# A change to a kernel

A Trainium2 kernel in Tile for eight cores. Each change is traced through the code before it is run; then its result is given, and at the end why.

## The inputs

From the reference program:

~~~python
kernel_name = 'mk_vit_tower_postln_d1_tok_img768_r4_138674'
~~~

The reference program's inputs, by name, type and shape, before any split over the cores:

~~~text
x: bfloat16 [8, 3, 512, 192]
L0_tok_freq_bands: bfloat16 [6]
L0_tok_W: bfloat16 [192, 6912]
L0_attn_w_qkv: bfloat16 [576, 192]
L0_attn_b_qkv: bfloat16 [576]
L0_attn_w_proj: bfloat16 [192, 192]
L0_attn_b_proj: bfloat16 [192]
L0_ffn_gate_w: bfloat16 [8, 192]
L0_ffn_w13: bfloat16 [8, 1024, 192]
L0_ffn_w2: bfloat16 [8, 192, 512]
L0_ffn_norm_w: bfloat16 [8, 192]
~~~

## The kernel

This version passes the check below. Parts that the changes do not touch are left out, as marked.

~~~python
from contextlib import nullcontext
import numpy as np
import concourse.bass as bass
from concourse import mybir
from concourse.kernels.custom_comms.mesh import tile_mesh_allgather_device
dt = mybir.dt
A = mybir.AluOpType
AF = mybir.ActivationFunctionType
AX = mybir.AxisListType
ET = mybir.EngineType
BF, F16, F32, I32 = dt.bfloat16, dt.float16, dt.float32, dt.int32
R8 = ("core_a", "core_b", "hbm")
ALL = [list(range(8))]
CAP = 1280.0
SLOTS = 64
SINSCALE = 6.2831845 / 65536.0
def input_shard_spec():
    return {
        "x": (R8, None, None, None),
        "L0_tok_W": (R8, None),
        "L0_ffn_w13": (R8, None, None),
        "L0_ffn_w2": (R8, None, None),
        "L0_ffn_norm_w": (R8, None),
    }
def kernel(tc, ins, outs):
    nc = tc.nc
    V, S, G, T, Y = nc.vector, nc.scalar, nc.gpsimd, nc.tensor, nc.sync
    out = outs[0]
    with tc.sbuf_pool(name="cst", bufs=1) as cst, tc.sbuf_pool(name="wk", bufs=2) as wk, \
            tc.psum_pool(name="big", bufs=2) as pbig, tc.psum_pool(name="sm", bufs=4) as psm:
        def C(shape, d, name):
            return cst.tile(shape, d, name=name)
        def W(shape, d, name, bufs=2):
            return wk.tile(shape, d, name=name, bufs=bufs)
        def SM(shape, d):
            return psm.tile(shape, d, name="sm")
        def BIG(shape=(128, 2, 512), d=F32):
            return pbig.tile(list(shape), d, name="big")
# ... lines 39 to 45 left out
        S.dma_start(out=w_r[:], in_=ins["L0_tok_W"][:, 6144:6912])
        Y.dma_start(out=x_s[:, 0:2, :], in_=xv[:, 0:2, :])
        S.dma_start(out=fqb[:], in_=ins["L0_tok_freq_bands"][:].partition_broadcast(128))
# ... lines 49 to 55 left out
        G.affine_select(out=idf[:], in_=idf[:], compare_op=A.not_equal, fill=1.0, base=0, pattern=[[-1, 128]], channel_multiplier=1)
# ... lines 57 to 82 left out
        PCS = [[0], [1, 2], [3, 4, 5]]
        mine = [C([128, 216 * len(p)], BF, f"wmine{k}") for k, p in enumerate(PCS)]
        ev = [C([128, 8, 216 * len(p)], BF, f"WT{k}") for k, p in enumerate(PCS)]
        WT = [e[:].rearrange("p r (j o) -> p r j o", o=24) for e in ev]
        WI = {i: (k, q) for k, p in enumerate(PCS) for q, i in enumerate(p)}
        dum = C([1, 1], F32, "dum")
# ... lines 89 to 107 left out
        def w_piece(pc):
            ps = SM([128, 9 * len(PCS[pc]), 24], BF)
            for q, i in enumerate(PCS[pc]):
                for s in range(2):
                    T.transpose(ps[:, 9 * q + 4 * s:9 * q + 4 * s + 4, :].rearrange("p j o -> p (j o)"), wv[:, 6 * s + i, :], idb[0:96, 0:96])
            for q, i in enumerate(PCS[pc]):
                for s in range(2):
                    T.transpose(ps[64 * s:64 * s + 64, 9 * q + 8, :], wr[:, 6 * s + i, :], idb[0:24, 0:24])
            if pc == 2:
                return lambda: V.tensor_copy(mine[pc][:], ps[:].rearrange("p j o -> p (j o)"))
            S.copy(mine[pc][:], ps[:].rearrange("p j o -> p (j o)"))
        def phase(hf, i, pool):
            hs = slice(256 * hf, 256 * hf + 256)
            ph = W([128, 9, 256], I32, "ph", 3)
            V.tensor_scalar(ph[:, 0:4, :], xT[:, 0:4, hs], fq[:, i:i + 1], None, A.mult)
            if not pool:
                V.tensor_scalar(ph[:, 4:8, :], xT[:, 0:4, hs], fq[:, i:i + 1], 16384.0, A.mult, A.add)
                V.tensor_scalar(ph[:, 8, :], xT[:, 4, hs], fq[:, i:i + 1], off[:, 0:1], A.mult, A.add)
            else:
                V.tensor_scalar(ph[:, 4:6, :], xT[:, 0:2, hs], fq[:, i:i + 1], 16384.0, A.mult, A.add)
                G.tensor_scalar(ph[:, 6:8, :], xT[:, 2:4, hs], fq[:, i:i + 1], 16384.0, A.mult, A.add)
                G.tensor_scalar(ph[:, 8, :], xT[:, 4, hs], fq[:, i:i + 1], off[:, 0:1], A.mult, A.add)
            return ph
        sins = []
        def sin(c, ph):
            ft = W([128, 9, 256], F16, "ft", 4)
            lo = ph[:].rearrange("p a b -> p (a b)").bitcast(dt.int16).rearrange("p (a b t) -> p a b t", t=2, b=256)[:, :, :, 0]
            if c == 0:
                parts = [(slice(0, 4), slice(0, 256)), (slice(4, 9), slice(0, 256))]
            elif c == 11:
                parts = [(slice(0, 9), slice(0, 128)), (slice(0, 9), slice(128, 256))]
            else:
                parts = [(slice(0, 9), slice(0, 256))]
            for a, b in parts:
                sins.append(S.activation(ft[:, a, b], lo[:, a, b], AF.Sin, scale=SINSCALE).ins)
            return ft
        def tok_mm(acc, i, ft, tts=(0, 1)):
            for tt in tts:
                for j in range(9):
                    T.matmul(acc[:, tt, :], lhsT=ft[:, j, 128 * tt:128 * tt + 128], rhs=WT[WI[i][0]][:, :, 9 * WI[i][1] + j, :],
                             start=(i == 0 and j == 0 and tt == 0), stop=(i == 5 and j == 8), skip_group_check=True)
        h16s = {}
        def h_evac(hf, acc, tts=(0, 1)):
            if hf not in h16s:
                h16s[hf] = W([128, 2, 192], F16, "h16")
            h16 = h16s[hf]
            for tt in tts:
                V.tensor_copy(h16[:, tt, :], acc[:, tt, :])
            return h16
        def h_tr(hf, h16):
            hs = slice(256 * hf, 256 * hf + 256)
            ph = SM([128, 2, 256], F16)
            for tt in range(2):
                T.transpose(ph[:, 0, 128 * tt:128 * tt + 128], h16[:, tt, 0:128], idh[:])
            for tt in range(2):
                T.transpose(ph[0:64, 1, 128 * tt:128 * tt + 128], h16[:, tt, 128:192], idh[:])
            return lambda: (V.tensor_copy(hTa[:, hs], ph[:, 0, :]), V.tensor_copy(hTb[0:64, hs], ph[0:64, 1, :]))
        def qk_mm(ps, w, qd, hs):
            hsl = slice(12 * w + 4 * qd, 12 * w + 4 * qd + 4)
            T.matmul(ps, lhsT=qwa[:, hsl, :].rearrange("p a b -> p (a b)"), rhs=hTa[:, hs], start=True, stop=False)
            T.matmul(ps, lhsT=qwb[:, hsl, :].rearrange("p a b -> p (a b)"), rhs=hTb[:, hs], start=False, stop=True)
        def qkv_qk(hf, w, q0, q1):
            hs = slice(256 * hf, 256 * hf + 256)
            ps = SM([128, q1 - q0, 256], F32)
            for qd in range(q0, q1):
                qk_mm(ps[:, qd - q0, :], w, qd, hs)
            def evac():
                if w:
                    V.tensor_copy(qkT[:, 2, q0:q1, hs], ps[:])
                else:
                    for k in range(2):
                        V.tensor_scalar(qkT[:, k, q0:q1, hs], ps[:], em[:, k:k + 1], None, A.mult)
            return evac
        def qkv_v(hf, acc):
            for tt in range(2):
                t = 2 * hf + tt
                ts = slice(128 * t, 128 * t + 128)
                ps = SM([128, 12, 17], F32)
                T.matmul(ps[:], lhsT=hTa[:, ts], rhs=qwa[:, 24:36, 0:17], start=True, stop=False)
                T.matmul(ps[:], lhsT=hTb[:, ts], rhs=qwb[:, 24:36, 0:17], start=False, stop=True)
                V.tensor_copy(Vt[:, t, :, 0:17], ps[:])
            V.tensor_copy(h32[:, 2 * hf:2 * hf + 2, :], acc[:])
        def prep_attn():
            pa = SM([128, 36, 16], BF)
            pb = SM([64, 36, 16], BF)
            for j in range(6):
                T.transpose(pa[:, 6 * j:6 * j + 6, :].rearrange("p a b -> p (a b)"), wq_s[:, j, 0:128], idb[0:96, 0:96])
                T.transpose(pb[:, 6 * j:6 * j + 6, :].rearrange("p a b -> p (a b)"), wq_s[:, j, 128:192], idb[0:96, 0:96])
            return lambda: (V.tensor_copy(qwa[:, :, 0:16], pa[:]), V.tensor_copy(qwb[0:64, :, 0:16], pb[:]))
        def prep_proj():
            pa = SM([128, 192], BF)
            pb = SM([64, 192], BF)
            for j in range(2):
                T.transpose(pa[:, 96 * j:96 * j + 96], wp_s[:, j, 0:128], idb[0:96, 0:96])
                T.transpose(pb[:, 96 * j:96 * j + 96], wp_s[:, j, 128:192], idb[0:96, 0:96])
            return lambda: (V.tensor_copy(wpa[:], pa[:]), V.tensor_copy(wpb[0:64, :], pb[:]))
        exps = []
        main = [True]
        groups = [(a, kp, hp) for a in range(2) for kp in range(2) for hp in range(6)]
        Sq, Pq, O = [], [], []
        def attn_s(a, kp, hp):
            qs = slice(256 * a, 256 * a + 256)
            Sx = BIG([128, 2, 2, 256])
            qd, k = hp // 2, hp % 2
            for kk in range(2):
                kt = 2 * kp + kk
                for j in range(2):
                    p0 = 64 * j
                    T.matmul(Sx[:, j, kk, :], lhsT=qkT[p0:p0 + 64, 2, qd, 128 * kt:128 * kt + 128],
                             rhs=qkT[p0:p0 + 64, k, qd, qs], start=True, stop=True, tile_position=(p0, 0))
            return Sx
        def attn_e(Sx):
            P = W([128, 2, 2, 256], BF, "P", 8)
            with tc.issue_after(sins[-1]) if main[0] else nullcontext():
                exps.append(S.activation(P[:].rearrange("p a b c -> p (a b c)"), Sx[:].rearrange("p a b c -> p (a b c)"), AF.Exp, scale=0.25).ins)
            return P
        def new_o():
            return SM([128, 2, 256], F32), SM([128, 256], F32)
        def attn_pv(g):
            a, kp, hp = groups[g]
            qd = hp // 2
            for kk in range(2):
                kt = 2 * kp + kk
                for j in range(4):
                    o = O[a][0][32 * j:32 * j + 32, qd, :] if qd < 2 else O[a][1][32 * j:32 * j + 32, :]
                    T.matmul(o, lhsT=Vt[:, kt, 4 * qd + j, :], rhs=Pq[g + j % 2][:, j // 2, kk, :],
                             start=(kp == 0 and kk == 0 and qd != 1), stop=(kp == 1 and kk == 1), skip_group_check=True, tile_position=(0, 32 * j))
        chunks = [(hf, i) for hf in range(2) for i in range(6)]
        idh = C([128, 128], F16, "idh")
# ... lines 237 to 239 left out
        bp_s = C([96, 2], BF, "bp_s")
        nwa = C([128, 1], BF, "nwa")
        nwb = C([128, 1], BF, "nwb")
        ltm = C([128, 8, 8], F32, "ltm")
        ones = C([128, 128], BF, "ones")
        ut = C([128, 128], BF, "ut")
        uti = C([128, 128], BF, "uti")
        iota = C([128, SLOTS], BF, "iota")
        msk = C([128, 4, 10], BF, "msk")
        def small_loads():
            Y.dma_start(out=qwb[64:65, :, 0:16], in_=ins["L0_attn_b_qkv"][:].rearrange("(a h d) -> a h d", a=1, d=16))
            Y.dma_start(out=wpb[64:65, :], in_=ins["L0_attn_b_proj"][:].unsqueeze(0))
            nwv = ins["L0_ffn_norm_w"][:, :].flatten().unsqueeze(1)
            Y.dma_start(out=g_s[:], in_=ins["L0_ffn_gate_w"][:, :])
            Y.dma_start(out=bp_s[:], in_=ins["L0_attn_b_proj"][:].rearrange("(j p) -> p j", p=96))
            Y.dma_start(out=nwa[:], in_=nwv[0:128, :])
            for k in range(2):
                Y.dma_start(out=nwb[64 * k:64 * k + 64, :], in_=nwv[128:192, :])
        def late_loads(after):
            lds = [Y.dma_start(out=w13_s[:], in_=ins["L0_ffn_w13"][:, :, :].flatten().rearrange("(m p c) -> p m c", m=8, p=128)),
                   Y.dma_start(out=w2_s[:], in_=ins["L0_ffn_w2"][:, :, :].flatten().rearrange("(j p h) -> p j h", p=96, h=512))]
            for ld in lds:
                tc.add_manual_dep(ld.ins, after.name, mybir.DependencyInfo(mybir.DependencyClass.Sync, mybir.DependencyReason.DATA), reason="after the W exchange")
            pid = Y.partition_id()
            tab = np.zeros((8, 8, 8), np.float32)
            for r in range(8):
                tab[r, :r, :] = 1.0
            ltab = nc.inline_tensor(tab.reshape(8, 64))
            Y.dma_start(out=ltm[:].rearrange("p r e -> p (r e)"), in_=ltab[bass.ds(pid, 1), :].partition_broadcast(128).rearrange("p a f -> p (a f)"))
        def late_consts():
            G.memset(ones[:], 1.0)
            G.memset(ut[:], 1.0)
            G.affine_select(out=ut[:], in_=ut[:], compare_op=A.is_gt, fill=0.0, base=0, pattern=[[1, 128]], channel_multiplier=-1)
            G.memset(uti[:], 1.0)
            G.affine_select(out=uti[:], in_=uti[:], compare_op=A.is_ge, fill=0.0, base=0, pattern=[[1, 128]], channel_multiplier=-1)
            G.iota(iota[:], pattern=[[1, SLOTS]], base=1, channel_multiplier=0, allow_small_or_imprecise_dtypes=True)
        EW1 = C([128, 8, 1536], F16, "EW1")
        EW2 = C([128, 8, 768], F16, "EW2")
        def prep_gate():
# ... lines 279 to 284 left out
            G.tensor_copy(wpx[:, :, 192], bp_s[:])
            V.tensor_reduce(gm[:], g_s[:], AX.X, A.add)
            V.tensor_scalar(gm[:], gm[:], 1.0 / 192.0, None, A.mult)
            V.tensor_scalar(gc[:], g_s[:], gm[:, 0:1], None, A.subtract)
            yield
            V.tensor_copy(gs3[:, 0, :], gc[:])
            V.tensor_tensor(gr[:], gc[:], gs3[:, 0, :], A.subtract)
            V.tensor_copy(gs3[:, 1, :], gr[:])
            V.tensor_tensor(gs3[:, 2, :], gr[:], gs3[:, 1, :], A.subtract)
            yield
            pg = SM([128, 2, 8], F32)
            T.transpose(pg[:, 0, :], gc[:, 0:128], idf[0:8, 0:8])
            T.transpose(pg[0:64, 1, :], gc[:, 128:192], idf[0:8, 0:8])
            pj = SM([96, 2, 3, 8], BF)
            for j in range(2):
                for k in range(3):
                    T.transpose(pj[:, j, k, :], gs3[:, k, 96 * j:96 * j + 96], idb[0:8, 0:8])
            yield
            gj = C([96, 2, 24], BF, "gj")
            V.tensor_copy(gj[:], pj[:].rearrange("p j k e -> p j (k e)"))
# ... lines 305 to 307 left out
            V.tensor_tensor(ghb[0:64, 8:16], pg[0:64, 1, :], ghb[0:64, 0:8], A.subtract)
            yield
            pw = SM([128, 2, 24], F32)
            for j in range(2):
                T.matmul(pw[:, 0, :], lhsT=wpx[:, j, 0:128], rhs=gj[:, j, :], start=(j == 0), stop=(j == 1), skip_group_check=True)
            for j in range(2):
                T.matmul(pw[0:65, 1, :], lhsT=wpx[:, j, 128:193], rhs=gj[:, j, :], start=False, stop=(j == 1), skip_group_check=True)
            yield
            wsum = C([128, 2, 8], F32, "wsum")
            V.tensor_reduce(wsum[:, 0, :], pw[:, 0, :].rearrange("p (k e) -> p e k", e=8), AX.X, A.add)
            V.tensor_reduce(wsum[0:65, 1, :], pw[0:65, 1, :].rearrange("p (k e) -> p e k", e=8), AX.X, A.add)
            V.tensor_copy(wga[:, 0:8], wsum[:, 0, :])
            V.tensor_copy(wgb[:, 0:8], wsum[0:65, 1, :])
            V.tensor_tensor(wga[:, 8:16], wsum[:, 0, :], wga[:, 0:8], A.subtract)
            V.tensor_tensor(wgb[:, 8:16], wsum[0:65, 1, :], wgb[:, 0:8], A.subtract)
        def prep_ffn():
            me = W([128, 2304], F16, "ft", 4)
            ps = SM([128, 8, 128], BF)
            for m in range(8):
                T.transpose(ps[:, m, :], w13_s[:, m, 0:128], idb[:])
            yield
            V.tensor_scalar(me[:, 0:1024], ps[:].rearrange("p a b -> p (a b)"), nwa[:, 0:1], None, A.mult)
            yield
            ps = SM([128, 4, 128], BF)
            for m in range(8):
                p0 = 64 * (m // 4)
                T.transpose(ps[p0:p0 + 64, m % 4, :], w13_s[:, m, 128:192], idb[:])
            yield
            V.tensor_scalar(me[:, 1024:1536], ps[:].rearrange("p a b -> p (a b)"), nwb[:, 0:1], None, A.mult)
            yield
            ps = SM([128, 4, 192], BF)
            for k in range(4):
                for j in range(2):
                    T.transpose(ps[:, k, 96 * j:96 * j + 96], w2_s[:, j, 128 * k:128 * k + 128], idb[0:96, 0:96])
            yield
            V.tensor_copy(me[:, 1536:2304], ps[:].rearrange("p a b -> p (a b)"))
            with tc.collective(replica_groups=ALL, shared_outs=[EW1[:], EW2[:]], sems=2) as cc:
                i1 = cc.remote_dma_broadcast_einops(EW1[:], me[:, 0:1536], remote_sem=cc.sems[0], repeat="R p f -> S p R f")
                i2 = cc.remote_dma_broadcast_einops(EW2[:], me[:, 1536:2304], remote_sem=cc.sems[1], repeat="R p f -> S p R f")
                cc.wait_inc(cc.sems[0], i1, acquire=[EW1[:]])
                cc.wait_inc(cc.sems[1], i2, acquire=[EW2[:]])
        def v_bound():
            V.tensor_reduce(vb[:, 0:1], Vt[:, :, :, 0:16], AX.XYZ, A.max, apply_absolute_value=True)
            V.tensor_scalar(vb[:, 0:1], vb[:, 0:1], 16.0, None, A.is_lt)
        wga = C([128, 16], F16, "wga")
        wgb = C([65, 16], F16, "wgb")
        gha = C([128, 16], F16, "gha")
        ghb = C([65, 16], F16, "ghb")
        vb = C([128, 2], F32, "vb")
        def rsqrt(v, n, name):
            ti = W([128, n], I32, name + "_i")
            y = W([128, n], F32, name + "_y")
            q = W([128, n], F32, name + "_q")
            V.tensor_scalar(ti[:], v.bitcast(I32), 1, None, A.logical_shift_right)
            V.tensor_scalar(y[:].bitcast(I32), ti[:], -1.0, 1597463007.0, A.mult, A.add)
            for _ in range(2):
                V.scalar_tensor_tensor(q[:], y[:], -0.5, y[:], A.mult, A.mult)
                V.tensor_tensor(q[:], q[:], v, A.mult)
                V.scalar_tensor_tensor(y[:], q[:], 1.5, y[:], A.add, A.mult)
            return y
        x1 = C([128, 4, 192], F32, "x1")
        wgt = C([128, 4, 8], F32, "wgt")
        z = C([128, 4, 256], F16, "z")
        zg = W([128, 2, 2, 8, 2 * SLOTS], F16, "ph", 3)
        Pm = W([128, 2, 8, 2 * SLOTS], F16, "ft", 4)
        def post_half(a):
            qs = slice(256 * a, 256 * a + 256)
            tl = slice(2 * a, 2 * a + 2)
            o16 = W([128, 2, 12, 16], F16, "o16")
            rec = W([128, 2, 12], F32, "rec")
            zs = W([128, 2, 12], F32, "zsum")
            oU = W([128, 3, 256], F16, "oU")
            V.tensor_scalar(oU[:, 0:2, :], O[a][0][:], 0.0625, None, A.mult)
            yield
            pt = SM([128, 2, 12, 32], F16)
            def norm_tr(q0, q1):
                for qt in range(2):
                    for qd in range(q0, q1):
                        T.transpose(pt[:, qt, 4 * qd:4 * qd + 4, :].rearrange("p h d -> p (h d)"), oU[:, qd, 128 * qt:128 * qt + 128], idh[:])
            def norm(q0, q1):
                hh = slice(4 * q0, 4 * q1)
                V.tensor_copy(zs[:, :, hh], pt[:, :, hh, 16])
                V.reciprocal(rec[:, :, hh], zs[:, :, hh])
                V.tensor_tensor(o16[:, :, hh, :], pt[:, :, hh, 0:16], rec[:, :, hh].unsqueeze(3).to_broadcast([128, 2, 4 * (q1 - q0), 16]), A.mult)
            norm_tr(0, 2)
            yield
            norm(0, 2)
            V.tensor_scalar(oU[:, 2, :], O[a][1][:], 0.0625, None, A.mult)
            yield
            norm_tr(2, 3)
            yield
            norm(2, 3)
            yield
            po = SM([128, 2, 256], F16)
            ov = o16[:].rearrange("p t h d -> p t (h d)")
            for qt in range(2):
                T.transpose(po[:, 0, 128 * qt:128 * qt + 128], ov[:, qt, 0:128], idh[:])
            for qt in range(2):
                T.transpose(po[0:64, 1, 128 * qt:128 * qt + 128], ov[:, qt, 128:192], idh[:])
            yield
            V.tensor_copy(oTa[:, qs], po[:, 0, :])
            V.tensor_copy(oTb[0:64, qs], po[0:64, 1, :])
            yield
            yv = W([128, 2, 192], F32, "yv")
            st = W([128, 2, 6], F32, "st")
            mv = W([128, 2, 2], F32, "mv")
            lr = W([128, 2, 8], F32, "lr")
            m8 = W([128, 2, 8], F32, "m8")
            ps = SM([128, 2, 256], F32)
            for qt in range(2):
                ts = slice(256 * a + 128 * qt, 256 * a + 128 * qt + 128)
                terms = [(oTa, wga, 16), (oTb, wgb, 16), (hTa, gha, 16), (hTb, ghb, 16)]
                for k, (l, r, n) in enumerate(terms):
                    T.matmul(ps[:, qt, 192:192 + n], lhsT=l[:, ts], rhs=r[0:l.shape[0], 0:n], start=(qt == 0 and k == 0), stop=(k == 3), skip_group_check=True)
            for qt in range(2):
                ts = slice(256 * a + 128 * qt, 256 * a + 128 * qt + 128)
                T.matmul(ps[:, qt, 0:192], lhsT=oTa[:, ts], rhs=wpa[:], start=False, stop=False, skip_group_check=True)
                T.matmul(ps[:, qt, 0:192], lhsT=oTb[:, ts], rhs=wpb[:], start=False, stop=True, skip_group_check=True)
            yield
            V.tensor_reduce(lr[:], ps[:, :, 192:208].rearrange("p q (s e) -> p q e s", e=8), AX.X, A.add)
            for qt in range(2):
                V.max(out=m8[:, qt, :], in_=lr[:, qt, :])
            V.tensor_tensor(msk[:, tl, 0:8], lr[:], m8[:, :, 1:2].to_broadcast([128, 2, 8]), A.is_ge)
            V.tensor_tensor(yv[:], ps[:, :, 0:192], h32[:, tl, :], A.add)
            for qt in range(2):
                V.bn_stats(st[:, qt, :], yv[:, qt, :])
            for qt in range(2):
                V.bn_aggr(mv[:, qt, :], st[:, qt, :])
            yield
            pq = SM([128, 2, 8], F32)
            T.matmul(pq[:], lhsT=uti[:], rhs=msk[:, tl, 0:8], start=True, stop=True)
            yield
            sl = W([128, 2, 8], BF, "sl")
            V.tensor_tensor(sl[:], pq[:], msk[:, tl, 0:8], A.mult)
            for qt in range(2):
                V.tensor_tensor(Pm[:, a, :, SLOTS * qt:SLOTS * qt + SLOTS], iota[:].unsqueeze(1).to_broadcast([128, 8, SLOTS]), sl[:, qt, :].unsqueeze(2).to_broadcast([128, 8, SLOTS]), A.is_equal)
            ve = W([128, 2, 2], F32, "ve")
            V.tensor_scalar(ve[:, 0, :], mv[:, :, 1], 1e-5, None, A.add)
            V.tensor_scalar(ve[:, 1, :], mv[:, :, 1], 1.0 + 0.25e-6, 0.25e-11, A.mult, A.add)
            rs = rsqrt(ve[:].rearrange("p a b -> p (a b)"), 4, "r1")
            for qt in range(2):
                t = 2 * a + qt
                V.tensor_scalar(z[:, t, 0:192], yv[:, qt, :], mv[:, qt, 0:1], rs[:, 2 + qt:3 + qt], A.subtract, A.mult)
                V.tensor_copy(z[:, t, 192:256], z[:, t, 128:192])
            for qt in range(2):
                t = 2 * a + qt
                G.tensor_scalar(x1[:, t, :], yv[:, qt, :], mv[:, qt, 0:1], rs[:, qt:qt + 1], A.subtract, A.mult)
            yield
            for qt in range(2):
                t = 2 * a + qt
                pgs = []
                for k in range(2):
                    pg = SM([128, 8, SLOTS], F32)
                    T.matmul(pg[:], lhsT=z[:, t, 128 * k:128 * k + 128], rhs=Pm[:, a, :, SLOTS * qt:SLOTS * qt + SLOTS], start=True, stop=True)
                    pgs.append(pg)
                yield
                V.tensor_copy(zg[:, a, 0, :, SLOTS * qt:SLOTS * qt + SLOTS], pgs[0][:])
                S.copy(zg[:, a, 1, :, SLOTS * qt:SLOTS * qt + SLOTS], pgs[1][:])
                yield
            mid = W([128, 2], F32, "mid")
            V.tensor_tensor(mid[:], m8[:, :, 0], m8[:, :, 1], A.add)
            dl = W([128, 2, 8], F32, "dl")
            V.scalar_tensor_tensor(dl[:], mid[:].unsqueeze(2).to_broadcast([128, 2, 8]), -0.5, lr[:], A.mult, A.add)
            for qt in range(2):
                S.activation(dl[:, qt, :], dl[:, qt, :], AF.Tanh, scale=rs[:, qt:qt + 1])
            V.scalar_tensor_tensor(wgt[:, tl, :], dl[:], 1.0, msk[:, tl, 0:8], A.add, A.mult)
            bz = W([128, 4], F32, "bz")
            V.tensor_reduce(bz[:, 0:1], zs[:].rearrange("p a h -> p (a h)"), AX.X, A.max)
            V.tensor_reduce(bz[:, 1:2], zs[:].rearrange("p a h -> p (a h)"), AX.X, A.min)
            V.tensor_reduce(bz[:, 2:3], sl[:].rearrange("p a e -> p (a e)"), AX.X, A.max)
            V.tensor_scalar(bz[:, 0:1], bz[:, 0:1], 3750.0, None, A.is_lt)
            V.tensor_scalar(bz[:, 1:2], bz[:, 1:2], 0.0625, None, A.is_gt)
            V.tensor_scalar(msk[:, 2 * a, 9:10], bz[:, 2:3], float(SLOTS) + 0.5, None, A.is_lt)
            V.tensor_tensor(bz[:, 0:1], bz[:, 0:1], bz[:, 1:2], A.mult)
            V.tensor_tensor(msk[:, 2 * a, 8:9], bz[:, 0:1], vb[:, 0:1], A.mult)
        cw = C([128, 4, 8], F32, "cw")
        pos = C([128, 4, 8], F32, "pos")
        bs = C([128, 8, 8], F32, "bs")
        base = C([128, 8], F32, "base")
        cwb = C([128, 4, 8], F16, "cwb")
        cnt = C([128, 10], F32, "cnt")
        fl = C([1, 2], F32, "fl")
        fli = C([1, 2], I32, "fli")
        sc1 = C([128, 4], F32, "sc1")
        allc = C([128, 8, 10], F32, "allc")
        Pw = W([128, 2, 8, 2 * SLOTS], F16, "ft", 4)
        def counts():
            pc = SM([128, 10], F32)
            for t in range(4):
                T.matmul(pc[:], lhsT=ones[:], rhs=msk[:, t, :], start=(t == 0), stop=(t == 3))
            V.tensor_copy(cnt[:], pc[:])
            tile_mesh_allgather_device(tc, allc[:], cnt[:], "R p f -> S p R f", replica_groups=ALL)
        def route():
            pp = SM([128, 8], F32)
            for t in range(4):
                T.matmul(pp[:], lhsT=ut[:], rhs=msk[:, t, 0:8], start=(t == 0), stop=(t == 3))
            V.tensor_copy(pos[:, 0, :], pp[:])
            for t in range(3):
                V.tensor_tensor(pos[:, t + 1, :], pos[:, t, :], msk[:, t, 0:8], A.add)
            yield
            if main[0]:
                V.tensor_reduce(fl[:], allc[0:1, :, 8:10].rearrange("p r e -> p e r"), AX.X, A.min)
                V.tensor_copy(fli[:], fl[:])
            V.tensor_tensor(bs[:], allc[:, :, 0:8], ltm[:], A.mult)
            V.tensor_reduce(base[:], bs[:].rearrange("p r e -> p e r"), AX.X, A.add)
            V.tensor_scalar(base[:], base[:], -1.0, CAP, A.mult, A.add)
            V.tensor_tensor(pos[:], pos[:], base[:].unsqueeze(1).to_broadcast([128, 4, 8]), A.is_lt)
            V.scalar_tensor_tensor(cw[:], pos[:], 0.5, wgt[:], A.mult, A.mult)
            V.tensor_reduce(sc1[:], cw[:], AX.X, A.add)
            V.tensor_scalar(sc1[:], sc1[:], 1.0, None, A.add)
            V.tensor_copy(cwb[:], cw[:])
            for t in range(4):
                if t % 2 == 0:
                    yield
                c = slice(SLOTS * (t % 2), SLOTS * (t % 2) + SLOTS)
                V.tensor_tensor(Pw[:, t // 2, :, c], Pm[:, t // 2, :, c], cwb[:, t, :].unsqueeze(2).to_broadcast([128, 8, SLOTS]), A.mult)
        ys = W([128, 2, 8, 192], F16, "wsag", 1)
        GU, HID = {}, {}
        def moe_up(a, e):
            wa = EW1[:, e, 0:1024].rearrange("p (m h) -> p m h", h=128)
            wb = EW1[:, e, 1024:1536].rearrange("p (m h) -> p m h", h=128)
            gu = BIG([128, 2, 4, 128])
            for j in range(4):
                for w in range(2):
                    T.matmul(gu[:, w, j, :], lhsT=wa[:, 4 * w + j, :], rhs=zg[:, a, 0, e, :], start=(j == 0), stop=False, skip_group_check=True)
            for j in range(4):
                for w in range(2):
                    T.matmul(gu[:, w, j, :], lhsT=wb[64 * w:64 * w + 64, j, :], rhs=zg[64 * w:64 * w + 64, a, 1, e, :], start=False, stop=True, skip_group_check=True)
            sg = W([128, 4, 128], F16, "sg", 3)
            with tc.issue_after(exps[-1]):
                S.activation(sg[:], gu[:, 0], AF.Silu)
            hid = W([128, 4, 128], F16, "hid", 3)
            V.tensor_tensor(hid[:], gu[:, 1], sg[:], A.mult)
            HID[a, e] = hid
        def moe_down(a, e):
            w2 = EW2[:, e, :].rearrange("p (k d) -> p k d", d=192)
            py = SM([128, 192], F32)
            for k in range(4):
                T.matmul(py[:], lhsT=HID[a, e][:, k, :], rhs=w2[:, k, :], start=(k == 0), stop=(k == 3))
            S.copy(ys[:, a, e, :], py[:])
        yo = W([128, 4, 192], F32, "wy", 1)
        PTs = {}
        def scat_prep(a):
            pt = SM([128, 8, 128], F16)
            for e in range(8):
                T.transpose(pt[:, e, :], Pw[:, a, e, :], idh[:])
            PTs[a] = W([128, 8, 128], F16, "PT")
            V.tensor_copy(PTs[a][:], pt[:])
        def final(a, dense=False):
            PT = None if dense else PTs[a]
            acc = [] if dense else [SM([128, 192], F32), SM([128, 192], F32)]
            for e in range(0 if dense else 8):
                for tt in range(2):
                    T.matmul(acc[tt][:], lhsT=PT[64 * tt:64 * tt + 64, e, :], rhs=ys[64 * tt:64 * tt + 64, a, e, :],
                             start=(e == 0), stop=(e == 7), skip_group_check=True)
            st = W([128, 2, 6], F32, "fst")
            mv = W([128, 2, 2], F32, "fmv")
            for tt in range(2):
                t = 2 * a + tt
                if not dense:
                    V.scalar_tensor_tensor(yo[:, t, :], x1[:, t, :], sc1[:, t:t + 1], acc[tt][:], A.mult, A.add)
            for tt in range(2):
                t = 2 * a + tt
                V.bn_stats(st[:, tt, :], yo[:, t, :])
            for tt in range(2):
                V.bn_aggr(mv[:, tt, :], st[:, tt, :])
            yield
            ve = W([128, 2], F32, "fve")
            V.tensor_scalar(ve[:], mv[:, :, 1], 1e-5, None, A.add)
            rs = rsqrt(ve[:], 2, "rf")
            ob = W([128, 384], BF, "ob")
            for tt in range(2):
                t = 2 * a + tt
                V.tensor_scalar(ob[:, 192 * tt:192 * tt + 192], yo[:, t, :], mv[:, tt, 0:1], rs[:, tt:tt + 1], A.subtract, A.mult)
            ag = W([128, 8, 384], BF, "ph", 3)
            tile_mesh_allgather_device(tc, ag[:], ob[:], "R p f -> S p R f", replica_groups=ALL)
            ov = out[:, :, :].rearrange("r (p t) c -> p r (t c)", t=4)
            Y.dma_start(out=ov[:, :, 384 * a:384 * a + 384], in_=ag[:])
        def run(gen, n=1):
            for _ in range(n):
                next(gen, None)
        with tc.manual_schedule(engines={ET.PE, ET.DVE, ET.Activation, ET.Pool}):
            S.activation(dum[:], dum[:], AF.Sin)
            V.memset(hTa[:], 0.0)
            pw0 = BIG()
            for k in range(7):
                T.matmul(pw0[:, k % 2, :], lhsT=hTa[:, 0:128], rhs=hTa[:], start=True, stop=True)
            G.tensor_copy(idh[:], idf[:])
            V.memset(qwa[:], 0.0)
# ... lines 597 to 601 left out
            V.memset(Vt[:], 0.0)
            V.memset(msk[:], 0.0)
            V.memset(ghb[64:65, :], 0.0)
            V.tensor_scalar(fq[:], fqb[:], 65536.0, None, A.mult)
            w_piece(0)
            x_transposes(0)
# ... lines 608 to 617 left out
            def tok_step(c):
# ... lines 619 to 644 left out
                if c == 11:
# ... lines 646 to 653 left out
                    tok_mm(accs[hf], i, fts[c], (1,))
                else:
                    tok_mm(accs[hf], i, fts[c])
                if c == 0:
# ... lines 658 to 672 left out
                if c == 10:
                    dl_["k2"] = qkv_qk(0, 1, 2, 3)
                    dl_["q2"] = qkv_qk(0, 0, 2, 3)
            with tc.collective(replica_groups=ALL, shared_outs=[e[:] for e in ev], sems=3) as cc:
                def send(k):
                    return cc.remote_dma_broadcast_einops(ev[k][:], mine[k][:], remote_sem=cc.sems[k], repeat="R p f -> S p R f")
                def recv(k, inc):
                    cc.wait_inc(cc.sems[k], inc, acquire=[ev[k][:]])
# ... lines 681 to 689 left out
            def grp(g):
                Sq.append(attn_s(*groups[g]))
                Pq.append(attn_e(Sq[g]))
# ... lines 693 to 702 left out
            grp(7)
            O.append(new_o())
            attn_pv(0)
            pf, p0, p1 = prep_ffn(), post_half(0), post_half(1)
            qe = []
            def q_pe(q0, q1):
                qe.append(qkv_qk(1, 0, q0, q1))
            def q_dve():
                qe.pop()()
            pv = {9: 2, 11: 4, 12: 6, 13: 8, 14: 10, 15: 12, 17: 14, 19: 16, 21: 18, 22: 20}
            extra = {
                8: [lambda: run(pf)],
                9: [lambda: run(pf), lambda: q_pe(0, 2)],
                10: [q_dve, lambda: run(pf)],
                11: [lambda: run(pf), lambda: run(pf)],
                12: [lambda: run(pf), lambda: q_pe(2, 3)],
                13: [q_dve],
                14: [lambda: run(p0)],
                15: [lambda: run(p0)],
                16: [lambda: run(p0)],
                17: [lambda: run(p0)],
                18: [lambda: run(p0), lambda: run(p0)],
                19: [lambda: run(p0), lambda: run(p0)],
                20: [lambda: run(p0), lambda: run(p0)],
                21: [lambda: run(p0)],
                22: [lambda: run(p0)],
                23: [lambda: run(p0), lambda: run(p1)],
            }
            for g in range(8, 24):
                grp(g)
                if g == 15:
                    O.append(new_o())
                if g in pv:
                    attn_pv(pv[g])
                for f in extra[g]:
                    f()
            attn_pv(22)
        run(p0, 2)
        for e in range(8):
            moe_up(0, e)
            run(p1, 2)
            if e == 0:
                v_bound()
                run(p0)
            if e == 7:
                run(p1, 20)
                counts()
                rt = route()
                run(rt)
            if e > 0:
                moe_down(0, e - 1)
        moe_down(0, 7)
        f0 = final(0)
        for e in range(8):
            moe_up(1, e)
            if e > 0:
                moe_down(1, e - 1)
            run(rt)
            if e == 2:
                scat_prep(0)
            if e in (4, 5):
                run(f0)
        moe_down(1, 7)
        run(f0, 9)
        scat_prep(1)
        f1 = final(1)
        run(f1, 9)
        def row_max(t):
            ts = slice(128 * t, 128 * t + 128)
            mx = W([128, 12], F32, "rec")
            nm = W([128, 12, 32], F16, "o16")
            V.memset(nm[:], 0.0)
            for hp in range(6):
                qd, k = hp // 2, hp % 2
                Sx = BIG([128, 2, 512])
                for j in range(2):
                    p0 = 64 * j
                    T.matmul(Sx[:, j, :], lhsT=qkT[p0:p0 + 64, k, qd, ts], rhs=qkT[p0:p0 + 64, 2, qd, :], start=True, stop=True, tile_position=(p0, 0))
                V.tensor_reduce(mx[:].rearrange("p (q j k) -> p q j k", j=2, k=2)[:, qd, :, k], Sx[:], AX.X, A.max)
            V.tensor_scalar(nm[:, :, 16], mx[:], -1.0 / 64.0, None, A.mult)
            pn = SM([128, 3, 128], F16)
            for qd in range(3):
                T.transpose(pn[:, qd, :], nm[:, 4 * qd:4 * qd + 4, :].rearrange("p h d -> p (h d)"), idh[:])
            for k in range(2):
                V.scalar_tensor_tensor(qkT[:, k, :, ts], pn[:], em[:, k:k + 1], qkT[:, k, :, ts], A.mult, A.add)
        def moe_dense():
            zT = W([128, 2, 512], F16, "P", 8)
# ... lines 790 to 794 left out
            for t in range(4):
                V.tensor_scalar(yo[:, t, :], x1[:, t, :], sc1[:, t:t + 1], None, A.mult)
            for e in range(8):
                wa = EW1[:, e, 0:1024].rearrange("p (m h) -> p m h", h=128)
# ... lines 799 to 801 left out
                for j in range(4):
                    gu = BIG()
                    for w in range(2):
                        T.matmul(gu[:, w, :], lhsT=wa[:, 4 * w + j, :], rhs=zT[:, 0, :], start=True, stop=False)
                    for w in range(2):
                        T.matmul(gu[:, w, :], lhsT=wb[64 * w:64 * w + 64, j, :], rhs=zT[64 * w:64 * w + 64, 1, :], start=False, stop=True)
                    sg = W([128, 512], F16, "sg", 3)
                    S.activation(sg[:], gu[:, 0, :], AF.Silu)
                    V.tensor_tensor(hid[:, j, :], gu[:, 1, :], sg[:], A.mult)
                for tp in range(2):
                    py = SM([128, 2, 192], F32)
                    for q in range(2):
                        t = 2 * tp + q
                        for k in range(4):
                            T.matmul(py[:, q, :], lhsT=hid[:, k, 128 * t:128 * t + 128], rhs=w2[:, k, :], start=(q == 0 and k == 0), stop=(k == 3), skip_group_check=True)
                    for q in range(2):
                        t = 2 * tp + q
                        V.scalar_tensor_tensor(yo[:, t, :], py[:, q, :], cw[:, t, e:e + 1], yo[:, t, :], A.mult, A.add)
        main[0] = False
        soft = nc.values_load(fli[0:1, 0:1], min_val=0, max_val=256)
        slot = nc.values_load(fli[0:1, 1:2], min_val=0, max_val=256)
        with tc.If(soft + slot < 512):
            with tc.If(soft < 256):
                for t in range(4):
                    row_max(t)
                for a in range(2):
# ... lines 828 to 832 left out
                    run(post_half(a), 20)
                counts()
                run(route(), 2)
            moe_dense()
            for a in range(2):
                run(final(a, True), 9)
~~~

## The check

Each version is built for the chip and then run in the instruction-level simulator with its race detector on. The run must end, and the outputs must be finite and agree with the reference within bounds. A version can fail by a data race, a semaphore race, a deadlock, NaN or inf, wrong values, a read of memory that it has not written, or a refusal by the build. The simulator fills memory that was never written with NaN and refuses most reads of bytes that still belong to an earlier tile. Tile gives a tile its slot at its first write; tiles of one tag take their slots in the order in which the code first writes them, while other ready work may be reordered; a deadlock over slots is found when the kernel is built.

## Change 1, to the kernel above

~~~diff
--- before.py
+++ after.py
@@ -246,6 +246,8 @@
         uti = C([128, 128], BF, "uti")
         iota = C([128, SLOTS], BF, "iota")
         msk = C([128, 4, 10], BF, "msk")
+        nhalf = C([128, 4], F32, "nhalf")
+        G.memset(nhalf[:], -0.5)
         def small_loads():
             Y.dma_start(out=qwb[64:65, :, 0:16], in_=ins["L0_attn_b_qkv"][:].rearrange("(a h d) -> a h d", a=1, d=16))
             Y.dma_start(out=wpb[64:65, :], in_=ins["L0_attn_b_proj"][:].unsqueeze(0))
@@ -355,15 +357,8 @@
         ghb = C([65, 16], F16, "ghb")
         vb = C([128, 2], F32, "vb")
         def rsqrt(v, n, name):
-            ti = W([128, n], I32, name + "_i")
             y = W([128, n], F32, name + "_y")
-            q = W([128, n], F32, name + "_q")
-            V.tensor_scalar(ti[:], v.bitcast(I32), 1, None, A.logical_shift_right)
-            V.tensor_scalar(y[:].bitcast(I32), ti[:], -1.0, 1597463007.0, A.mult, A.add)
-            for _ in range(2):
-                V.scalar_tensor_tensor(q[:], y[:], -0.5, y[:], A.mult, A.mult)
-                V.tensor_tensor(q[:], q[:], v, A.mult)
-                V.scalar_tensor_tensor(y[:], q[:], 1.5, y[:], A.add, A.mult)
+            G.tensor_tensor(y[:], v, nhalf[:, 0:n], A.pow)
             return y
         x1 = C([128, 4, 192], F32, "x1")
         wgt = C([128, 4, 8], F32, "wgt")
@@ -377,7 +372,12 @@
             rec = W([128, 2, 12], F32, "rec")
             zs = W([128, 2, 12], F32, "zsum")
             oU = W([128, 3, 256], F16, "oU")
-            V.tensor_scalar(oU[:, 0:2, :], O[a][0][:], 0.0625, None, A.mult)
+            def evac_o(dst, src):
+                if a:
+                    S.activation(dst, src, AF.Copy, scale=0.0625)
+                else:
+                    V.tensor_scalar(dst, src, 0.0625, None, A.mult)
+            evac_o(oU[:, 0:2, :], O[a][0][:])
             yield
             pt = SM([128, 2, 12, 32], F16)
             def norm_tr(q0, q1):
@@ -392,7 +392,7 @@
             norm_tr(0, 2)
             yield
             norm(0, 2)
-            V.tensor_scalar(oU[:, 2, :], O[a][1][:], 0.0625, None, A.mult)
+            evac_o(oU[:, 2, :], O[a][1][:])
             yield
             norm_tr(2, 3)
             yield
@@ -429,22 +429,22 @@
                 V.max(out=m8[:, qt, :], in_=lr[:, qt, :])
             V.tensor_tensor(msk[:, tl, 0:8], lr[:], m8[:, :, 1:2].to_broadcast([128, 2, 8]), A.is_ge)
             V.tensor_tensor(yv[:], ps[:, :, 0:192], h32[:, tl, :], A.add)
-            for qt in range(2):
-                V.bn_stats(st[:, qt, :], yv[:, qt, :])
-            for qt in range(2):
-                V.bn_aggr(mv[:, qt, :], st[:, qt, :])
             yield
             pq = SM([128, 2, 8], F32)
             T.matmul(pq[:], lhsT=uti[:], rhs=msk[:, tl, 0:8], start=True, stop=True)
             yield
+            for qt in range(2):
+                V.bn_stats(st[:, qt, :], yv[:, qt, :])
+            for qt in range(2):
+                V.bn_aggr(mv[:, qt, :], st[:, qt, :])
             sl = W([128, 2, 8], BF, "sl")
             V.tensor_tensor(sl[:], pq[:], msk[:, tl, 0:8], A.mult)
-            for qt in range(2):
-                V.tensor_tensor(Pm[:, a, :, SLOTS * qt:SLOTS * qt + SLOTS], iota[:].unsqueeze(1).to_broadcast([128, 8, SLOTS]), sl[:, qt, :].unsqueeze(2).to_broadcast([128, 8, SLOTS]), A.is_equal)
             ve = W([128, 2, 2], F32, "ve")
             V.tensor_scalar(ve[:, 0, :], mv[:, :, 1], 1e-5, None, A.add)
             V.tensor_scalar(ve[:, 1, :], mv[:, :, 1], 1.0 + 0.25e-6, 0.25e-11, A.mult, A.add)
             rs = rsqrt(ve[:].rearrange("p a b -> p (a b)"), 4, "r1")
+            for qt in range(2):
+                V.tensor_tensor(Pm[:, a, :, SLOTS * qt:SLOTS * qt + SLOTS], iota[:].unsqueeze(1).to_broadcast([128, 8, SLOTS]), sl[:, qt, :].unsqueeze(2).to_broadcast([128, 8, SLOTS]), A.is_equal)
             for qt in range(2):
                 t = 2 * a + qt
                 V.tensor_scalar(z[:, t, 0:192], yv[:, qt, :], mv[:, qt, 0:1], rs[:, 2 + qt:3 + qt], A.subtract, A.mult)
@@ -461,16 +461,12 @@
                     T.matmul(pg[:], lhsT=z[:, t, 128 * k:128 * k + 128], rhs=Pm[:, a, :, SLOTS * qt:SLOTS * qt + SLOTS], start=True, stop=True)
                     pgs.append(pg)
                 yield
-                V.tensor_copy(zg[:, a, 0, :, SLOTS * qt:SLOTS * qt + SLOTS], pgs[0][:])
+                if a:
+                    S.copy(zg[:, a, 0, :, SLOTS * qt:SLOTS * qt + SLOTS], pgs[0][:])
+                else:
+                    V.tensor_copy(zg[:, a, 0, :, SLOTS * qt:SLOTS * qt + SLOTS], pgs[0][:])
                 S.copy(zg[:, a, 1, :, SLOTS * qt:SLOTS * qt + SLOTS], pgs[1][:])
                 yield
-            mid = W([128, 2], F32, "mid")
-            V.tensor_tensor(mid[:], m8[:, :, 0], m8[:, :, 1], A.add)
-            dl = W([128, 2, 8], F32, "dl")
-            V.scalar_tensor_tensor(dl[:], mid[:].unsqueeze(2).to_broadcast([128, 2, 8]), -0.5, lr[:], A.mult, A.add)
-            for qt in range(2):
-                S.activation(dl[:, qt, :], dl[:, qt, :], AF.Tanh, scale=rs[:, qt:qt + 1])
-            V.scalar_tensor_tensor(wgt[:, tl, :], dl[:], 1.0, msk[:, tl, 0:8], A.add, A.mult)
             bz = W([128, 4], F32, "bz")
             V.tensor_reduce(bz[:, 0:1], zs[:].rearrange("p a h -> p (a h)"), AX.X, A.max)
             V.tensor_reduce(bz[:, 1:2], zs[:].rearrange("p a h -> p (a h)"), AX.X, A.min)
@@ -480,6 +476,14 @@
             V.tensor_scalar(msk[:, 2 * a, 9:10], bz[:, 2:3], float(SLOTS) + 0.5, None, A.is_lt)
             V.tensor_tensor(bz[:, 0:1], bz[:, 0:1], bz[:, 1:2], A.mult)
             V.tensor_tensor(msk[:, 2 * a, 8:9], bz[:, 0:1], vb[:, 0:1], A.mult)
+            yield
+            mid = W([128, 2], F32, "mid")
+            V.tensor_tensor(mid[:], m8[:, :, 0], m8[:, :, 1], A.add)
+            dl = W([128, 2, 8], F32, "dl")
+            V.scalar_tensor_tensor(dl[:], mid[:].unsqueeze(2).to_broadcast([128, 2, 8]), -0.5, lr[:], A.mult, A.add)
+            for qt in range(2):
+                S.activation(dl[:, qt, :], dl[:, qt, :], AF.Tanh, scale=rs[:, qt:qt + 1])
+            V.scalar_tensor_tensor(wgt[:, tl, :], dl[:], 1.0, msk[:, tl, 0:8], A.add, A.mult)
         cw = C([128, 4, 8], F32, "cw")
         pos = C([128, 4, 8], F32, "pos")
         bs = C([128, 8, 8], F32, "bs")
@@ -520,7 +524,7 @@
                 if t % 2 == 0:
                     yield
                 c = slice(SLOTS * (t % 2), SLOTS * (t % 2) + SLOTS)
-                V.tensor_tensor(Pw[:, t // 2, :, c], Pm[:, t // 2, :, c], cwb[:, t, :].unsqueeze(2).to_broadcast([128, 8, SLOTS]), A.mult)
+                (G if t > 1 else V).tensor_tensor(Pw[:, t // 2, :, c], Pm[:, t // 2, :, c], cwb[:, t, :].unsqueeze(2).to_broadcast([128, 8, SLOTS]), A.mult)
         ys = W([128, 2, 8, 192], F16, "wsag", 1)
         GU, HID = {}, {}
         def moe_up(a, e):
@@ -534,8 +538,7 @@
                 for w in range(2):
                     T.matmul(gu[:, w, j, :], lhsT=wb[64 * w:64 * w + 64, j, :], rhs=zg[64 * w:64 * w + 64, a, 1, e, :], start=False, stop=True, skip_group_check=True)
             sg = W([128, 4, 128], F16, "sg", 3)
-            with tc.issue_after(exps[-1]):
-                S.activation(sg[:], gu[:, 0], AF.Silu)
+            S.activation(sg[:], gu[:, 0], AF.Silu)
             hid = W([128, 4, 128], F16, "hid", 3)
             V.tensor_tensor(hid[:], gu[:, 1], sg[:], A.mult)
             HID[a, e] = hid
@@ -552,14 +555,16 @@
             for e in range(8):
                 T.transpose(pt[:, e, :], Pw[:, a, e, :], idh[:])
             PTs[a] = W([128, 8, 128], F16, "PT")
-            V.tensor_copy(PTs[a][:], pt[:])
+            S.copy(PTs[a][:], pt[:])
         def final(a, dense=False):
-            PT = None if dense else PTs[a]
             acc = [] if dense else [SM([128, 192], F32), SM([128, 192], F32)]
             for e in range(0 if dense else 8):
+                if e == 7:
+                    yield
                 for tt in range(2):
-                    T.matmul(acc[tt][:], lhsT=PT[64 * tt:64 * tt + 64, e, :], rhs=ys[64 * tt:64 * tt + 64, a, e, :],
+                    T.matmul(acc[tt][:], lhsT=PTs[a][64 * tt:64 * tt + 64, e, :], rhs=ys[64 * tt:64 * tt + 64, a, e, :],
                              start=(e == 0), stop=(e == 7), skip_group_check=True)
+            yield
             st = W([128, 2, 6], F32, "fst")
             mv = W([128, 2, 2], F32, "fmv")
             for tt in range(2):
@@ -709,64 +714,77 @@
                 qe.append(qkv_qk(1, 0, q0, q1))
             def q_dve():
                 qe.pop()()
-            pv = {9: 2, 11: 4, 12: 6, 13: 8, 14: 10, 15: 12, 17: 14, 19: 16, 21: 18, 22: 20}
+            pv = {9: 2, 11: 4, 12: 6, 13: 8, 14: 10, 15: 12, 16: 14, 18: 16, 20: 18, 22: 20}
             extra = {
-                8: [lambda: run(pf)],
-                9: [lambda: run(pf), lambda: q_pe(0, 2)],
-                10: [q_dve, lambda: run(pf)],
-                11: [lambda: run(pf), lambda: run(pf)],
-                12: [lambda: run(pf), lambda: q_pe(2, 3)],
-                13: [q_dve],
-                14: [lambda: run(p0)],
-                15: [lambda: run(p0)],
-                16: [lambda: run(p0)],
-                17: [lambda: run(p0)],
-                18: [lambda: run(p0), lambda: run(p0)],
-                19: [lambda: run(p0), lambda: run(p0)],
-                20: [lambda: run(p0), lambda: run(p0)],
+                8: [lambda: run(pf, 2)],
+                9: [lambda: run(pf, 2)],
+                10: [lambda: run(pf), lambda: q_pe(0, 2)],
+                11: [q_dve],
+                12: [],
+                13: [lambda: q_pe(2, 3)],
+                14: [lambda: run(p0), q_dve],
+                15: [lambda: run(p0, 2)],
+                16: [lambda: run(p0, 2)],
+                17: [lambda: run(p0, 2)],
+                18: [lambda: run(p0, 2)],
+                19: [lambda: run(p0)],
+                20: [],
                 21: [lambda: run(p0)],
-                22: [lambda: run(p0)],
+                22: [],
                 23: [lambda: run(p0), lambda: run(p1)],
             }
+            run(pf)
             for g in range(8, 24):
                 grp(g)
                 if g == 15:
+                    run(p0)
                     O.append(new_o())
                 if g in pv:
                     attn_pv(pv[g])
                 for f in extra[g]:
                     f()
+            S.activation(dum[:], dum[:], AF.Silu)
+            run(p0)
             attn_pv(22)
-        run(p0, 2)
-        for e in range(8):
-            moe_up(0, e)
-            run(p1, 2)
-            if e == 0:
-                v_bound()
-                run(p0)
-            if e == 7:
-                run(p1, 20)
-                counts()
-                rt = route()
-                run(rt)
-            if e > 0:
-                moe_down(0, e - 1)
-        moe_down(0, 7)
-        f0 = final(0)
-        for e in range(8):
-            moe_up(1, e)
-            if e > 0:
-                moe_down(1, e - 1)
-            run(rt)
-            if e == 2:
-                scat_prep(0)
-            if e in (4, 5):
-                run(f0)
-        moe_down(1, 7)
-        run(f0, 9)
-        scat_prep(1)
-        f1 = final(1)
-        run(f1, 9)
+            run(p0)
+            run(p1)
+            for e in range(8):
+                moe_up(0, e)
+                run(p1, 0 if e == 0 else 1)
+                if e == 7:
+                    counts()
+                if e > 0:
+                    moe_down(0, e - 1)
+                run(p1)
+                if e == 0:
+                    v_bound()
+                if e in (1, 2):
+                    run(p0)
+            rt = route()
+            f0, f1 = final(0), final(1)
+            for e in range(8):
+                moe_up(1, e)
+                if e == 0:
+                    moe_down(0, 7)
+                    run(p1)
+                    run(rt)
+                else:
+                    moe_down(1, e - 1)
+                if e == 3:
+                    run(rt, 2)
+                if e == 4:
+                    scat_prep(0)
+                    run(rt)
+                if e == 5:
+                    run(f0, 2)
+                if e == 6:
+                    run(f0, 2)
+                    scat_prep(1)
+                if e == 7:
+                    run(f0)
+                    run(f1)
+            moe_down(1, 7)
+            run(f1, 9)
         def row_max(t):
             ts = slice(128 * t, 128 * t + 128)
             mx = W([128, 12], F32, "rec")
~~~

### Trace

1. The hunks in the diff's order.
 - `nhalf` [128,4] F32 goes into `cst`, memset on Pool.
 - `rsqrt` becomes one Pool `tensor_tensor` with `A.pow`; tags `_i` and `_q` go.
 - `evac_o` sends the two `oU` evacuations to ScalarE when a is 1.
 - `bn_stats`/`bn_aggr` move behind the `pq` matmul; `Pm` moves behind `rsqrt`.
 - `zg[:, 1, 0]` is copied by ScalarE.
 - The `mid`/`dl`/`wgt` block moves behind the `bz` block and a new yield.
 - `Pw` for t of 2 and 3 moves to Pool.
 - `issue_after(exps[-1])` is dropped in `moe_up`.
 - `PTs` is copied by ScalarE; `final` reads `PTs[a]` late and has two new yields.
 - The `pv`/`extra` tables change, and the MoE loops enter `manual_schedule`. Tags "sm" (4 banks), "big" (2) and "P" (8) are affected.

2. `rsqrt`. In `G.tensor_tensor(y[:], v, nhalf[:, 0:n], A.pow)` both inputs and the output are SBUF F32, [128,4] or [128,2], so Pool touches no PSUM. `nhalf` is memset in full before any call, and n is at most 4. `v` is a variance plus an epsilon, or a scaled one plus 0.25e-11, so it is not negative, and the result is y = v^-0.5, the quantity that the bit trick approximated. The Trainium skill does not say whether the Pool ALU takes pow; this residue stays open. Its next Pool reader, `x1`, uses `rs` as a scalar on the same partitions, and Tile draws the dependence.

3. New ScalarE operands. `S.activation(dst, src, AF.Copy, scale=0.0625)` reads PSUM F32 and writes SBUF F16. ScalarE reads PSUM at any dtype and computes func(scale*in+bias), which is the same product as before. `S.copy` of `pgs` and of the F16 `pt` are also PSUM-to-SBUF. The targets are SBUF, so the 4-byte PSUM write rule is not met.

4. Segments of `post_half`, counted by yields: s1 evac 0:2; s2 `norm_tr(0,2)`; s3 norm and evac 2; s4 `norm_tr(2,3)`; s5 norm; s6 `po`; s7 `oTa`/`oTb`; s8 `ps`; s9 `lr`, `msk`, `yv`; s10 `pq`; s11 statistics, `Pm`, `z`, `x1`; s12 `pg` pair; s13 copies; s14 `pg` pair; s15 copies; s16 `bz` and `msk` 8:10; s17 `wgt`. `yv`, `st`, `mv` are generator locals, so the moved statistics read written bytes.

5. Does p0 reach s15 before `moe_up(0, 0)`? g=14 gives s1; g=15 gives s2, then s3 and s4; g=16 s5, s6; g=17 s7, s8; g=18 s9, s10; g=19 s11; g=21 s12; g=23 s13. The two calls behind the loop give s14 and s15. All of `zg[:, 0]` is therefore written first.

6. Is `O[0]` complete at s1? Groups 0 to 11 are a=0; `pv[14]` is 10, and `attn_pv(10)` precedes `extra[14]`. Yes. For p1, s1 at g=23 reads `O[1][0]`, qd 0 and 1. Those end with groups 18 to 21: `attn_pv(18)` at 20 and `attn_pv(20)` at 22. `O[1][1]` ends with `attn_pv(22)`, and s3 of p1 runs in e=0, later.

7. Query tiles of half 1. `q_pe(0, 2)` at g=10, `q_dve` at 11, and group 12 is the first a=1 group. `q_pe(2, 3)` at 13, evacuated at 14; qd=2 is first used at g=16. Both are in time.

8. "P" slots. Tile g needs g-8 released: g=10 needs P2, consumed by `attn_pv(2)` at 9; g=12 needs P4, consumed at 11; g=15 needs P7, consumed at 12; g=22 needs P14, consumed at 16; g=23 needs P15, also by `attn_pv(14)` at 16. No wait points forward in PE order.

9. "sm" slots, which could deadlock under a fixed order. `pf` has six segments: one before the loop, two at g=8, two at 9, one at 10. Each `ps` is read before the next one is written, so with `O[0][0]` at most two are live. `O[0][1]` is first written at g=11. At g=15, `O[0][0]` and the q tile are already read; `pt` and `O[1][0]` take the places beside `O[0][1]`. At 16 to 17 `pt`, `po` and `ps` follow in turn. At g=18 `O[1][1]` enters beside `O[1][0]` and `ps`. At g=21 there are `O[1][0]`, `O[1][1]` and two `pg`: exactly four. s14 needs two slots, and s13 was issued at g=23 on DVE and ScalarE. Then `pt` of p1 needs one, and s1 of p1 released `O[1][0]`. The count holds.

10. p1 in the first MoE loop. s2 comes before it; e=0 gives s3, e=1 s4 and s5, e=2 s6 and s7, e=3 s8 and s9, e=4 s10 and s11, e=5 s12 and s13, e=6 s14 and s15, e=7 s16, `counts`, then s17. The extra `run(p1)` of the next loop finds it exhausted, and `next(gen, None)` takes that. At e=5 live tiles are two `pg` plus one `py`; at e=6 the same.

11. Does `counts` read unwritten flags? It reads `msk` of four t. Columns 0:8 come from s9, columns 8:10 of t=0 from s16 of p0 at e=1, of t=2 from s16 of p1 at e=7, and the remainder from `V.memset(msk[:], 0.0)`. `vb` is set by `v_bound` at e=0, ahead of s16. `wgt` is not read by `counts`: p0 writes it at e=2 and p1 at e=7, before `route` forms `cw` at e=3 of the next loop.

12. `route` and `final`. `rt`: s1 at e=0; s2 and the first `Pw` pair at e=3; `scat_prep(0)` at e=4 follows them; the Pool pair at e=4 comes before `scat_prep(1)` at e=6. f0 starts at e=5 with `PTs[0]` set, and `moe_down(0, 7)` ran at e=0. f0 takes four segments by e=6; the call at e=7 is a no-op. f1 starts at e=7 with e 0..6, whose last row `moe_down(1, 6)` has just been issued; then `moe_down(1, 7)` precedes `run(f1, 9)`. Two `acc` banks plus one `py` stay under four.

13. Can in-order engines lock now? `gu` of e waits for `gu` of e-2, read by Silu and the `hid` product issued earlier. `hid` has three slots and at most two are live. Removing `issue_after` loses no data edge, and ScalarE order already puts every main-path Exp first. Pool sees `counts`' exchange before `Pw`, which needs its result anyway, and every core issues the exchanges in one order.

14. Fallback. `final(a, True)` has an empty e loop and never touches `PTs`; nine steps finish it. `post_half` in twenty steps covers seventeen segments. `run(route(), 2)` still covers `cw` and `sc1`. The middle of `moe_dense` is left out and untouched.

15. Space: one 16-byte tile added and four tags dropped.

16. Weighing. The riskiest new access is the p1 chain woven into the in-order MoE loops, closed by `run(p1, 0 if e == 0 else 1)`, which puts s16 ahead of `counts()` at e=7. Open is only pow on Pool. The forecast is a pass.

Verdict before the run: it passes the check (chance of passing: 82 in 100).

### Result

The version passed the check.

## Why change 1 passed

A near version read memory that it had not written, or went out of bounds:

~~~text
concourse.bass_interp.WorkerFailure: Worker process crashed during simulation: 2 (exit code 1), 4 (exit code 1), 5 (exit code 1), 6 (exit code 1), 7 (exit code 1)
Worker 2 raised RuntimeError: Attempt to read data for sbuf tensor vb_181 (id: 56) accessed memory that's uninitialized
(The other workers' errors are in this exception's `raised`, and on stderr.)
~~~

From that version to this one:

~~~diff
--- before.py
+++ after.py
@@ -728,5 +728,5 @@
                 17: [lambda: run(p0, 2)],
                 18: [lambda: run(p0, 2)],
-                19: [lambda: run(p0, 2)],
+                19: [lambda: run(p0)],
                 20: [],
                 21: [lambda: run(p0)],
@@ -747,5 +747,5 @@
             run(p0)
             attn_pv(22)
-            run(p0, 2)
+            run(p0)
             run(p1)
             for e in range(8):
~~~

The easiest place to break is the order of segment 16 of `post_half(0)` against `v_bound()`. Segment 16 ends with `V.tensor_tensor(msk[:, 2 * a, 8:9], bz[:, 0:1], vb[:, 0:1], A.mult)`, and on the main path `vb` is first written by `v_bound()` at e == 0 of the MoE loop. That code decides the case: a generator segment is emitted where `run` calls it, so its reads must follow the writer in code order.

In the passing version p0 has run 13 segments after g == 23, and the two single calls give 14 and 15. Segments 16 and 17 wait for `if e in (1, 2): run(p0)`, one and two passes after `v_bound()`.

The near version has `19: [lambda: run(p0, 2)]` and `run(p0, 2)` after `attn_pv(22)`. That makes 14 segments by g == 23, 15 at `run(p0)`, and 16 and 17 before the loop begins. Segment 16 then reads `vb` before any write, which is the message's uninitialised `vb_181`. By the count either extra step alone reaches segment 16 too early (not run).

In the kernel before the change, `run(p0)` stood directly behind `v_bound()` at e == 0 and held the final segment.

The trace in hindsight. The forecast was right. Steps 4, 5 and 11 together decided it: seventeen segments, 15 of p0 done before the MoE loop, and `vb` set at e=0 ahead of segment 16 at e=1. Step 16 named the p1 chain as the riskiest access, while the near version broke on p0; step 11 had already closed that read. Step 2 left pow on Pool open: the pass shows that the build and the simulator take it, and says nothing about the chip. The bank counts of step 9 and the segment counts of steps 10 and 12 hold on recount.

To carry over. When a change alters how many generator segments run at each call, recount from the first call to the last, and check that the segment reading a late-written buffer still falls after the call that writes it.
